# A change to a kernel

A Trainium2 kernel in raw Bass. Each change is traced through the code before it is run; then its result is given, and at the end why.

## The inputs

From the reference program:

~~~python
kernel_name = 'mk_macaron_d1_jaxref_r8_8325b7'
~~~

The reference program's inputs, by name, type and shape:

~~~text
L0_attn_x: float32 [32, 256, 128]
L0_attn_A_log: float32 [128, 16]
L0_attn_B_param: float32 [128, 16]
L0_attn_C_param: float32 [128, 16]
L0_attn_log_dt: float32 [128]
L0_attn_in_w: float32 [256, 128]
L0_attn_in_b: float32 [256]
L0_attn_out_w: float32 [128, 128]
L0_attn_out_b: float32 [128]
L0_attn_ln_g: float32 [128]
L0_attn_ln_b: float32 [128]
L0_ffn_gamma_x: float32 [128]
L0_ffn_gamma_slot: float32 [128]
L0_ffn_slot_embeds: float32 [8, 64, 128]
L0_ffn_w1: float32 [128, 512]
L0_ffn_w2: float32 [512, 128]
~~~

## The kernel

This version passes the check below. Parts that the changes do not touch are left out, as marked.

~~~python
import math
from contextlib import ExitStack
import concourse.bass as bass
from concourse import mybir
F32 = mybir.dt.float32
F32R = mybir.dt.float32r
F16 = mybir.dt.float16
BF16 = mybir.dt.bfloat16
ALU = mybir.AluOpType
ACT = mybir.ActivationFunctionType
AX = mybir.AxisListType.X
P = 128
LN_EPS = 1e-5
RMS_EPS = 1e-12
LOG_A_MIN = math.log(1e-8)
DT_MIN, DT_MAX = 1e-4, 1.0
CLIP = 10.0
HALF = 4096.0
WIDE = 32768.0
def macaron_kernel(nc, x_in, A_log, B_param, C_param, log_dt, in_w, in_b, out_w, out_b,
                   ln_g, ln_b, gamma_x, gamma_slot, slot_embeds, w1, w2, out):
    NB, SEQ, D = x_in.shape
    TT = SEQ // P
    NT = NB * TT
    NS = A_log.shape[1]
    SLOTS = slot_embeds.shape[0] * slot_embeds.shape[1]
    ST = SLOTS // P
    HID = w1.shape[1]
    HT = HID // P
    assert D == P and TT == 2 and ST == 4 and HT == 4 and NB % 2 == 0
    CH = 8
    NCH = D // CH
    RING = 6
    LAG0 = SEQ // 2 - 1
    KP = 384
    XCH = 8
    XB = NB // XCH
    x_dram = x_in.rearrange("b (h p) d -> p (b h) d", p=P)
    out_dram = out.rearrange("b (h p) d -> p (b h) d", p=P)
    resp_dram = nc.dram_tensor("resp_dram", [D, 2, KP], F16, kind="Internal")
    ctx = ExitStack()
    with ctx:
        def sb(name, shape, dt=F32, where=ctx):
            return where.enter_context(nc.sbuf_tensor(name, shape, dt))
        def psum(name, shape):
            return ctx.enter_context(nc.psum_tensor(name, shape, F32))
        def sem(name):
            return ctx.enter_context(nc.semaphore(name))
        x = sb("x", [P, NT, D])
        ident = sb("ident", [P, P])
# ... lines 51 to 80 left out
        upd = sb("upd", [P, TT, D])
        sig = sb("sig", [P, TT, D])
        rsig = sb("rsig", [P, TT, D])
        xn = sb("xn", [P, 2, TT, D + 1], F32)
        xTh = sb("xTh", [P, 2, SEQ], F32R)
        xTl = sb("xTl", [P, 2, SEQ], F32R)
        E_c = sb("E_c", [P, TT, SLOTS], F32)
        E_d = sb("E_d", [P, TT, SLOTS], F32)
        E_cTh = sb("E_cTh", [P, 2, ST, SEQ], F16)
        E_cTl = sb("E_cTl", [P, 2, ST, SEQ], F16)
        slots_n = sb("slots_n", [P, ST, D], F32)
        sTh = sb("sTh", [P, SLOTS], F32R)
        sTl = sb("sTl", [P, SLOTS], F32R)
        hT = sb("hT", [P, HT, SLOTS], F32)
        proch = sb("proch", [P, ST, D], F16)
        procl = sb("procl", [P, ST, D], F16)
        cscale = sb("cscale", [P, 1])
        colmax = sb("colmax", [P, ST], F32)
        ncolmax = sb("ncolmax", [P, ST], BF16)
        rowmax = sb("rowmax", [P, TT], F32)
        nrowmax = sb("nrowmax", [P, TT], F32)
        rowsum = sb("rowsum", [P, 2, TT], F32)
        rrow = sb("rrow", [P, TT], F32)
        hrrow = sb("hrrow", [P, 2, TT], F32)
        rslot = sb("rslot", [P, 2, 2], F32)
        setup = ExitStack()
        raw_w1 = sb("raw_w1", [P, HID], F32, setup)
        raw_se = sb("raw_se", [P, ST, D], F32, setup)
        raw_in = sb("raw_in", [P, 2, D], F32, setup)
# ... lines 110 to 156 left out
        oscale = sb("oscale", [P, 1], F32, setup)
        brep = sb("brep", [P, 2 * D], F32, setup)
        setup.close()
        toep = sb("toep", [P, RING, CH, 2, SEQ], F16)
        res, resb, yg, updc = xc, xm, mT[:, SEQ:].rearrange("p (h d) -> p h d", h=TT), sig
        bankL = psum("bankL", [P, TT, SLOTS])
        bankT = psum("bankT", [P, 2, 512])
        bankH = psum("bankH", [P, 2, 512])
        bankM = psum("bankM", [P, 2, 512])
        LT = bankT[:, :, :].rearrange("p a (s t) -> p (a s) t", t=SEQ)
        SC = 130
        slot_ps = bankH[:, :, 0:2 * SC].rearrange("p a (s c) -> p a s c", c=SC)
        w_se, w_g, w_w1, w_w2, w_ssm, w_io = (sem(n) for n in ("w_se", "w_g", "w_w1", "w_w2", "w_ssm", "w_io"))
        x_in_s = [sem(f"x_in{c}") for c in range(XCH)]
        consts = sem("consts")
        dve_seq = sem("dve_seq")
        pool_seq = sem("pool_seq")
        se_sum, se_floor, se_scale, se_row = (sem(n) for n in ("se_sum", "se_floor", "se_scale", "se_row"))
        seT_ps, se_s, w1h_s, w1_s = (sem(n) for n in ("seT_ps", "se_s", "w1h_s", "w1_s"))
        wsum_s, bound_ps, b2_s, rb_s, w2_s = (sem(n) for n in ("wsum_s", "bound_ps", "b2_s", "rb_s", "w2_s"))
        bias_s, ones_s, rstd_s, EcTh_s, proch_s = (sem(n) for n in ("bias_s", "ones_s", "rstd_s", "EcTh_s", "proch_s"))
        n2_s, nrm_s, in_row, inT_ps, mix_set = (sem(n) for n in ("n2_s", "nrm_s", "in_row", "inT_ps", "mix_set"))
        ssm_exp, logA_s, powers_s, cbs_s = (sem(n) for n in ("ssm_exp", "logA_s", "powers_s", "cbs_s"))
        resp_s = sem("resp_s")
        resp_out = sem("resp_out")
        toep_s = [sem(f"toep{c}") for c in range(RING)]
        bn_s, mv_s, var_s, scale_s = (sem(n) for n in ("bn_s", "mv_s", "var_s", "scale_s"))
        mbn_s, mag_s, mvar_s = (sem(n) for n in ("mbn_s", "mag_s", "mvar_s"))
        xn_s, xT_ps, xTh_s, xT_s = (sem(n) for n in ("xn_s", "xT_ps", "xTh_s", "xT_s"))
        LT_ps, L_ps, Ld_ps = (sem(n) for n in ("LT_ps", "L_ps", "Ld_ps"))
        cmax_s, ncmax_s, rmax_s, nrmax_s = (sem(n) for n in ("cmax_s", "ncmax_s", "rmax_s", "nrmax_s"))
        Ec_s, Ed_s, EcT_ps, EcT_s = (sem(n) for n in ("Ec_s", "Ed_s", "EcT_ps", "EcT_s"))
        rrow_s, hrrow_s = sem("rrow_s"), sem("hrrow_s")
        slots_ps, rslot_s, slots_s = (sem(n) for n in ("slots_ps", "rslot_s", "slots_s"))
        sT_ps, sTh_s, sT_s = (sem(n) for n in ("sT_ps", "sTh_s", "sT_s"))
        h_ps, gelu_s, proc_ps, proc_s = (sem(n) for n in ("h_ps", "gelu_s", "proc_ps", "proc_s"))
        out_ps, x_s = sem("out_ps"), sem("x_s")
        mscale_s, xc_s, xm_s, mT_ps, mT_s = (sem(n) for n in ("mscale_s", "xc_s", "xm_s", "mT_ps", "mT_s"))
        uz_ps, e_s, zc_s, uh_s, u_s = (sem(n) for n in ("uz_ps", "e_s", "zc_s", "uh_s", "u_s"))
# ... lines 196 to 201 left out
        def steps(eng, body, first, loop_from, loop_to, last):
            for i in range(first, loop_from):
                body(i, i % 2, lambda k, i=i: 0 <= i + k < NB)
            with eng.Fori(0, (loop_to - loop_from) // 2, 1) as j:
                for p in range(2):
                    body(j * 2 + (loop_from + p), (loop_from + p) % 2, lambda k: True)
            for i in range(loop_to, last + 1):
                body(i, i % 2, lambda k, i=i: 0 <= i + k < NB)
        def h_bank(k):
            return (bankH[:, 0, :], bankH[:, 1, :], bankM[:, 0, :], bankH[:, 0, :])[k]
        def i_is(i, n):
            return type(i) is int and i == n
        def tile(t, n=1):
            return x[:, bass.ds(t, n), :]
        FFN1 = dict(first=-3, loop_from=3, loop_to=NB - 3, last=NB + 2)
        FFN2 = dict(first=-4, loop_from=2, loop_to=NB - 4, last=NB - 1)
        CONV_ROUNDS = NCH // RING
        def split3(eng, out_ap, ah, al, bh, bl, stop=True, start=True):
            eng.matmul(out_ap, ah, bh, start=start, stop=False)
            eng.matmul(out_ap, ah, bl, start=False, stop=False)
            return eng.matmul(out_ap, al, bh, start=False, stop=stop)
        def toeplitz(s, c, part, lag):
            return toep[:, s, c, part, lag:lag + P]
        def u_part(part, b):
            v = u[:, :, part, :].rearrange("p c (h b) -> p h c b", h=2)
            return v[:, :, :, bass.ds(b, 1)].rearrange("p h c o -> p h (c o)")
        u32 = u[:, :, :, :].rearrange("p c s n -> p (c s n)").bitcast(F32).rearrange("p (c n) -> p c n", n=2 * NB)
        def y_of(c, n):
            return u32[:, bass.ds(c, n), :]
        def conv_bank(s):
            b = (bankH, bankM, bankL)[s // 2]
            return b[:, s % 2, :].rearrange("p (c n) -> p c n", n=2 * NB)
        def conv_rounds(eng, chunk):
            with eng.Fori(0, CONV_ROUNDS, 1) as j:
                for s in range(RING):
                    chunk(j * RING + s, s, j)
            for s in range(NCH - CONV_ROUNDS * RING):
                chunk(CONV_ROUNDS * RING + s, s, CONV_ROUNDS)
        @block.sync
        def _(sp):
            sp.dma_start(raw_se[:, :, :], slot_embeds.rearrange("e t d -> (e t) d")
                         .rearrange("(s p) d -> p s d", p=P)).then_inc(w_se, 16)
            for c in range(XCH):
# ... lines 245 to 252 left out
                if c == 1:
                    sp.dma_start(raw_in[:, :, :], in_w.rearrange("(r p) d -> p r d", p=P)).then_inc(w_io, 16)
                    for r in range(2):
                        sp.dma_start(inb[:, r:r + 1], in_b[r * P:(r + 1) * P].rearrange("(p o) -> p o", o=1))\
                          .then_inc(w_io, 16)
                    sp.dma_start(grow[:, :], ln_g.partition_broadcast(P)).then_inc(w_io, 16)
                    sp.dma_start(brow[:, :], ln_b.partition_broadcast(P)).then_inc(w_io, 16)
                    sp.dma_start(raw_out[:, :], out_w).then_inc(w_io, 16)
                    sp.dma_start(obias[:, :], out_b.partition_broadcast(P)).then_inc(w_io, 16)
            sp.wait_ge(resp_s, 4)
            sp.dma_start(resp_dram[:, :, :], respp[:, :, :]).then_inc(resp_out, 16)
            sp.wait_ge(resp_out, 16)
            sp.wait_ge(mix_set, 1)
            for c in range(NCH):
                s = c % RING
                if c >= RING:
                    sp.wait_ge(conv_ps, c - RING + 1)
                for part in range(2):
                    src = bass.AP(resp_dram, c * CH * 2 * KP + part * KP,
                                  [[1, P], [2 * KP, CH], [1, SEQ]])
                    sp.dma_start(toep[:, s, :, part, :], src).then_inc(toep_s[s], 16)
            with sp.Fori(0, NB // 2, 1) as j:
                sp.wait_ge(x_s, j * 2 + (NB + 2))
                sp.dma_start(out_dram[:, bass.ds(j * 4, 4), :], x[:, bass.ds(j * 4, 4), :]).then_inc(stored, 16)
            sp.wait_ge(stored, 16 * (NB // 2))
        @block.gpsimd
        def _(pool):
            pool.memset(ident[:, :], 0.0).then_inc(consts, 1)
            pool.memset(identb[:, :], 0.0).then_inc(consts, 1)
            pool.memset(flip[:, :], 0.0).then_inc(consts, 1)
            pool.wait_ge(consts, 3)
            for m in (ident, identb):
                pool.affine_select(out=m[:, :], in_=m[:, :], compare_op=ALU.not_equal, fill=1.0, base=0,
                                   pattern=[[-1, P]], channel_multiplier=1).then_inc(consts, 1)
            pool.affine_select(out=flip[:, :], in_=flip[:, :], compare_op=ALU.not_equal, fill=1.0, base=1 - P,
                               pattern=[[1, P]], channel_multiplier=1).then_inc(consts, 1)
            pool.iota(lags[:, :], pattern=[[1, SEQ]], base=0, channel_multiplier=0,
                      allow_small_or_imprecise_dtypes=True).then_inc(consts, 1)
            pool.memset(mhalf[:, :], -0.5).then_inc(consts, 1)
            pool.memset(half[:, :], 0.5).then_inc(consts, 1)
            pool.memset(mone[:, :], -1.0).then_inc(consts, 1)
            pool.wait_ge(consts, 10)
            count = [0]
            def link(ins):
                count[0] += 1
                ins.then_inc(pool_seq, 1)
                pool.wait_ge(pool_seq, count[0])
# ... lines 300 to 303 left out
            link(pool.tensor_scalar(logA[:, :], expA[:, :], dt[:, 0:1], -1.0, ALU.mult, ALU.mult))
            pool.tensor_scalar(logA[:, :], logA[:, :], LOG_A_MIN, 0.0, ALU.max, ALU.min).then_inc(logA_s, 1)
            def gains():
                link(pool.tensor_tensor(cb[:, :], Bp[:, :], Cp[:, :], ALU.mult))
# ... lines 308 to 318 left out
            def response(q):
                n = NS // 2
                pool.wait_ge(powers_s, (q + 1) * n)
                mine = powers[:, q * n:(q + 1) * n, :]
                link(pool.tensor_tensor(mine, mine, cb[:, q * n:(q + 1) * n].unsqueeze(2).to_broadcast([P, n, SEQ]),
                                        ALU.mult))
                while n > 1:
                    n //= 2
                    link(pool.tensor_tensor(mine[:, 0:n, :], mine[:, 0:n, :], mine[:, n:2 * n, :], ALU.add))
                if q == 1:
                    link(pool.tensor_tensor(resp[:, :], powers[:, 0, :], powers[:, NS // 2, :], ALU.add))
            def response_parts():
                pool.memset(respp[:, :, 0:LAG0], 0.0).then_inc(resp_s, 1)
                pool.memset(respp[:, :, LAG0 + SEQ:KP], 0.0).then_inc(resp_s, 1)
                pool.tensor_copy(respp[:, 0, LAG0:LAG0 + SEQ], resp[:, :]).then_inc(resp_s, 1)
                pool.wait_ge(resp_s, 3)
                pool.tensor_tensor(respp[:, 1, LAG0:LAG0 + SEQ], resp[:, :], respp[:, 0, LAG0:LAG0 + SEQ],
                                   ALU.subtract).then_inc(resp_s, 1)
            def centred(dst, b, done, value):
                t = b * TT
                pool.tensor_tensor(dst, tile(t, TT), nmean[:, bass.ds(t, TT)].unsqueeze(2).to_broadcast([P, TT, D]),
                                   ALU.add).then_inc(done, 1)
                pool.wait_ge(done, value)
            def ffn_scale(base, i, par, has):
                if has(3):
                    pool.wait_ge(var_s, i + (base + 4))
                    pool.tensor_tensor(scale_x[:, 1 - par, :], floor_var[:, 1 - par, :], mhalf[:, 0:TT], ALU.pow)\
                        .then_inc(scale_s, 1)
            def body1(i, par, has):
                if has(-2):
                    pool.wait_ge(mscale_s, i - 1)
                    if has(-3):
                        pool.wait_ge(mT_ps, i - 2)
                    centred(xc[:, :, :], i - 2, xc_s, i - 1)
                    pool.tensor_tensor(xm[:, :, :], xc[:, :, :], mix_scale[:, par, :].unsqueeze(2).to_broadcast([P, TT, D]),
                                       ALU.mult).then_inc(xm_s, 1)
                ffn_scale(0, i, par, has)
                if has(-1):
                    pool.wait_ge(mvar_s, 2 * i)
                    pool.tensor_tensor(mix_scale[:, 1 - par, :], mix_var[:, 0, 1 - par, :], mhalf[:, 0:TT],
                                       ALU.pow).then_inc(mscale_s, 1)
                    pool.tensor_tensor(rstd[:, bass.ds((i - 1) * TT, TT)], mix_var[:, 1, 1 - par, :], mhalf[:, 0:TT],
                                       ALU.pow).then_inc(rstd_s, 1)
                if i_is(i, -2):
                    gains()
                if i_is(i, -1):
                    pool.wait_ge(b2_s, 1)
                    pool.tensor_tensor(rb[:, :], b2[:, :], mhalf[:, 0:1], ALU.pow).then_inc(rb_s, 1)
                if i_is(i, 0):
                    pool.wait_ge(n2_s, 1)
                    pool.tensor_tensor(nrm[:, :], n2[:, :], mhalf[:, 0:1], ALU.pow).then_inc(nrm_s, 1)
                for q in range(2):
                    if i_is(i, q):
                        response(q)
                if i_is(i, 2):
                    response_parts()
            def residual(i, has):
                c = i + 4
                if has(3):
                    pool.wait_ge(upd_s, c)
                centred(res[:, :, :], c, rc_s, i + 5)
                pool.tensor_tensor(res2[:, :, :], res[:, :, :],
                                   rstd[:, bass.ds(c * TT, TT)].unsqueeze(2).to_broadcast([P, TT, D]),
                                   ALU.mult).then_inc(res_s, 1)
                pool.wait_ge(res_s, i + 5)
                pool.tensor_tensor(resb[:, :, :], res2[:, :, :], obias[:, :].unsqueeze(1).to_broadcast([P, TT, D]),
                                   ALU.add).then_inc(resb_s, 1)
            def body2(i, par, has):
                if i_is(i, -4):
# ... lines 388 to 397 left out
                    if not i_is(i, -4):
                        residual(i, has)
                ffn_scale(NB, i, par, has)
            steps(pool, body1, **FFN1)
            pool.wait_ge(mT_ps, NB)
            pool.wait_ge(rstd_s, NB)
            steps(pool, body2, **FFN2)
        @block.scalar
        def _(act):
# ... lines 407 to 426 left out
            def second_half(base, i):
                act.wait_ge(sT_ps, i + (base + 1))
                act.activation(sTh[:, :], bankM[:, 0, :], ACT.Copy).then_inc(sTh_s, 1)
                for k in range(HT):
                    act.wait_ge(h_ps, i * HT + (base * HT + k + 1))
                    act.activation(hT[:, k, :], h_bank(k), ACT.Gelu).then_inc(gelu_s, 1)
            def combine_weights(base, i, nxt):
                act.wait_ge(nrmax_s, i + (base + 2))
                for t in range(TT):
                    act.activation(E_c[:, t, :], bankL[:, t, :], ACT.Exp, bias=nrowmax[:, t:t + 1],
                                   accum_out=rowsum[:, nxt, t:t + 1]).then_inc(Ec_s, 1)
            def parts(base, i, nxt, has):
                if has(0):
                    act.wait_ge(proc_ps, i + (base + 1))
                    act.activation(proch[:, :, :].rearrange("p s d -> p (s d)"), bankH[:, 1, :], ACT.Copy)\
                       .then_inc(proch_s, 1)
                if has(1):
                    act.wait_ge(Ld_ps, i + (base + 2))
                    act.activation(E_d[:, :, :], bankL[:, :, :], ACT.Exp).then_inc(Ed_s, 1)
                    act.wait_ge(EcT_ps, i + (base + 2))
                    act.activation(E_cTh[:, nxt, :, :], LT, ACT.Copy, scale=HALF).then_inc(EcTh_s, 1)
            def body1(i, par, has):
                if has(0):
                    second_half(0, i)
                if has(1):
                    combine_weights(0, i, 1 - par)
                if has(-2):
                    act.wait_ge(mT_ps, i - 1)
                    act.activation(mT[:, :], bankH[:, 0, :], ACT.Copy).then_inc(mT_s, 1)
                parts(0, i, 1 - par, has)
                if has(-2):
                    uz = bankM[:, 0, :].rearrange("p (h r c) -> p h r c", h=2, r=2)
                    act.wait_ge(uz_ps, i - 1)
                    act.activation(u_part(0, i - 2), uz[:, :, 0, :], ACT.Copy).then_inc(uh_s, 1)
                    if has(-3):
                        act.wait_ge(e1_s, i - 2)
                    act.activation(sig[:, :, :], uz[:, :, 1, :], ACT.Exp, scale=-1.0).then_inc(e_s, 1)
                    act.activation(z[:, :, bass.ds(i - 2, 1), :].rearrange("p h o c -> p h (o c)"), uz[:, :, 1, :],
                                   ACT.Copy).then_inc(zc_s, 1)
            def body2(i, par, has):
                if has(0):
                    second_half(NB, i)
                if has(1):
                    combine_weights(NB, i, 1 - par)
                if has(4):
                    act.wait_ge(ygT_ps, i + 5)
                    act.activation(mT[:, 0:SEQ], bankH[:, 0, 0:SEQ], ACT.Copy).then_inc(ygT_s, 1)
                parts(NB, i, 1 - par, has)
            steps(act, body1, **FFN1)
            act.sem_inc(y_s, RING)
            def take_y(c, s, j):
                act.wait_ge(conv_ps, c + 1)
                act.activation(y_of(c * CH, CH), conv_bank(s), ACT.Copy).then_inc(y_s, 1)
# ... lines 480 to 482 left out
        def _(dve):
            count = [0]
            def link(ins):
                count[0] += 1
                ins.then_inc(dve_seq, 1)
                dve.wait_ge(dve_seq, count[0])
            for h in range(2):
                e = dve.memset(xn[:, h, :, D:D + 1], 1.0)
            dve.memset(ones[:, :], 1.0).then_inc(ones_s, 1)
            link(dve.memset(brep[:, 0:P], 0.0))
            link(dve.memset(brep[0:1, 0:P], 1.0))
# ... lines 494 to 498 left out
            dve.tensor_tensor(se_n[:, :, :], raw_se[:, :, :],
                              gslot[:, :].unsqueeze(1).to_broadcast([P, ST, D]), ALU.mult).then_inc(se_row, 1)
            dve.wait_ge(se_sum, 1)
            dve.tensor_scalar(ms[:, :], ss[:, :], 1.0 / D, RMS_EPS * RMS_EPS / D, ALU.mult, ALU.max).then_inc(se_floor, 1)
            def slots_scale():
                dve.wait_ge(se_row, 1)
                dve.wait_ge(se_scale, 1)
                for s in range(ST):
                    e = dve.tensor_scalar(se_n[:, s, :], se_n[:, s, :], sef[:, s:s + 1], None, ALU.mult)
                e.then_inc(se_row, 1)
            def slots_parts():
                dve.wait_ge(seT_ps, 1)
                link(dve.tensor_copy(seh[:, :], bankH[:, 0, :]))
                dve.tensor_tensor(sel[:, :], bankH[:, 0, :], seh[:, :].bitcast(F32), ALU.subtract).then_inc(se_s, 1)
            def w1_parts():
                dve.wait_ge(w_w1, 32)
                dve.wait_ge(w1h_s, 1)
                link(dve.tensor_scalar(w1g[:, :], raw_w1[:, :], gxcol[:, 0:1], None, ALU.mult))
                dve.tensor_tensor(w1l[:, :], w1g[:, :], w1h[:, :].bitcast(F32), ALU.subtract).then_inc(w1_s, 1)
            def in_rows():
                dve.wait_ge(w_io, 112)
                link(dve.tensor_tensor(inw[:, :, :], raw_in[:, :, :],
                                       brow[:, :].unsqueeze(1).to_broadcast([P, 2, D]), ALU.mult))
                link(dve.reduce_sum(bias[:, :], inw[:, :, :], AX))
                link(dve.tensor_tensor(bias[:, :], bias[:, :], inb[:, :], ALU.add))
                link(dve.tensor_tensor(inw[:, :, :], raw_in[:, :, :],
                                       grow[:, :].unsqueeze(1).to_broadcast([P, 2, D]), ALU.mult))
                link(dve.tensor_tensor(insq[:, 0, :], inw[:, 0, :], inw[:, 0, :], ALU.mult))
                link(dve.reduce_sum(n2[:, :], insq[:, 0, :], AX))
                dve.tensor_scalar(n2[:, :], n2[:, :], float(D) * 1.01, 1e-30, ALU.mult, ALU.max).then_inc(n2_s, 1)
# ... lines 529 to 541 left out
            def in_parts():
                dve.wait_ge(inT_ps, 1)
                link(dve.tensor_copy(brep[:, :], bankH[:, 0, 0:2 * D]))
                dve.tensor_copy(inT[:, :], bankM[:, 0, 0:2 * D])
                dve.tensor_scalar(outT[:, :], bankM[:, 0, 2 * D:3 * D], oscale[:, 0:1], None, ALU.mult)\
                   .then_inc(bias_s, 1)
            def bias_parts():
                link(dve.tensor_copy(binh[:, :], brep[:, :]))
                link(dve.tensor_tensor(brep[:, :], brep[:, :], binh[:, :].bitcast(F32), ALU.subtract))
                dve.tensor_copy(binh[64:P, :], brep[64:P, :]).then_inc(mix_set, 1)
            def proc_bound():
                dve.wait_ge(bound_ps, 1)
                link(dve.reduce_max(w2max[:, :], bankH[:, 1, 0:D], AX))
                link(dve.tensor_tensor(b2[:, :], w2max[:, :], bankH[:, 1, D:D + 1], ALU.mult))
                dve.tensor_scalar(b2[:, :], b2[:, :], D * 1.01 / (WIDE * WIDE), 1e-30, ALU.mult, ALU.max)\
                   .then_inc(b2_s, 1)
            def w2_scale():
                dve.wait_ge(rb_s, 1)
                dve.wait_ge(w_w2, 16)
                dve.tensor_scalar(w2s[:, :, :], raw_w2[:, :, :], rb[:, 0:1], None, ALU.mult).then_inc(w2_s, 1)
                link(dve.reciprocal(bscale[:, :], rb[:, :]))
                link(dve.tensor_scalar(cscale[:, :], bscale[:, :], 0.5 / HALF, None, ALU.mult))
            def silu_z(i):
                z_b = z[:, :, bass.ds(i - 3, 1), :].rearrange("p h o c -> p h (o c)")
                dve.wait_ge(e1_s, i - 2)
                dve.reciprocal(rsig[:, :, :], upd[:, :, :]).then_inc(sig_s, 1)
                dve.wait_ge(sig_s, i - 2)
                dve.wait_ge(zc_s, i - 2)
                dve.tensor_tensor(z_b, z_b, rsig[:, :, :], ALU.mult).then_inc(z_s, 1)
            def ffn_body(base, i, par, has):
                first = base == 0
                nxt = 1 - par
                if has(1):
# ... lines 575 to 578 left out
                    dve.wait_ge(L_ps, i + (base + 2))
                    dve.reduce_max(rowmax[:, :], bankL[:, :, :], AX).then_inc(rmax_s, 1)
                    dve.wait_ge(LT_ps, i + (base + 2))
                    dve.reduce_max(colmax[:, :], LT, AX).then_inc(cmax_s, 1)
                    dve.wait_ge(rmax_s, i + (base + 2))
                    dve.tensor_scalar(nrowmax[:, :], rowmax[:, :], -1.0, None, ALU.mult).then_inc(nrmax_s, 1)
                    dve.wait_ge(cmax_s, i + (base + 2))
                    dve.tensor_scalar(ncolmax[:, :], colmax[:, :], -1.0, None, ALU.mult).then_inc(ncmax_s, 1)
                elif first and has(-1):
                    dve.wait_ge(x_s, i)
                elif not first and has(3):
# ... lines 590 to 592 left out
                if has(2):
                    dve.wait_ge(xT_ps, i + (base + 3))
                    dve.tensor_copy(xTh[:, par, :], bankM[:, 1, 0:SEQ]).then_inc(xTh_s, 1)
                    dve.wait_ge(xTh_s, i + (base + 3))
                    dve.tensor_tensor(xTl[:, par, :], bankM[:, 1, 0:SEQ], xTh[:, par, :].bitcast(F32),
# ... lines 598 to 645 left out
                if has(3):
                    dve.wait_ge(mv_s, i + (base + 4))
                    dve.tensor_scalar(floor_var[:, nxt, :], mean_var[:, nxt, :, 1],
                                      LN_EPS * RMS_EPS * RMS_EPS / D, None, ALU.max).then_inc(var_s, 1)
                if again:
                    dve.wait_ge(mag_s, i)
                    dve.tensor_scalar(mix_var[:, 0, nxt, :], new_mv[:, :, 1], 1.0 + LN_EPS, LN_EPS * LN_EPS,
                                      ALU.mult, ALU.add)
                    dve.tensor_scalar(mix_var[:, 1, nxt, :], new_mv[:, :, 1], LN_EPS, None, ALU.add).then_inc(mvar_s, 1)
                    dve.tensor_scalar(nmean[:, bass.ds((i - 1) * TT, TT)], new_mv[:, :, 0], -1.0, None, ALU.mult)\
                       .then_inc(mvar_s, 1)
                if first and i_is(i, 1):
                    in_parts()
                if first and has(-2):
                    uz = bankM[:, 0, :].rearrange("p (h r c) -> p h r c", h=2, r=2)
                    dve.wait_ge(uh_s, i - 1)
                    dve.wait_ge(zc_s, i - 1)
                    dve.tensor_tensor(u_part(1, i - 2), uz[:, :, 0, :], u_part(0, i - 2), ALU.subtract).then_inc(u_s, 1)
                side = not first and has(4)
                if side:
                    dve.wait_ge(resb_s, i + 5)
                    dve.wait_ge(o_ps, i + 5)
                    dve.tensor_tensor(upd[:, :, :], bankM[:, 0, 0:SEQ].rearrange("p (h d) -> p h d", h=2),
                                      resb[:, :, :], ALU.add).then_inc(upd_s, 1)
                if first and i_is(i, -1):
                    w2_scale()
                if has(1):
                    dve.wait_ge(Ec_s, i * TT + (base + 2) * TT)
                    dve.reciprocal(rrow[:, :], rowsum[:, nxt, :]).then_inc(rrow_s, 1)
                if side:
                    dve.wait_ge(upd_s, i + 5)
                    dve.tensor_scalar(updc[:, :, :], upd[:, :, :], CLIP, -CLIP, ALU.min, ALU.max).then_inc(updc_s, 1)
                if has(1):
                    dve.wait_ge(rrow_s, i + (base + 2))
                    dve.tensor_scalar(hrrow[:, nxt, :], rrow[:, :], cscale[:, 0:1], None, ALU.mult).then_inc(hrrow_s, 1)
                    dve.wait_ge(slots_ps, i + (base + 2))
                    dve.reciprocal(rslot[:, :, :], slot_ps[:, :, :, D]).then_inc(rslot_s, 1)
                if side:
                    dve.wait_ge(updc_s, i + 5)
                    dve.tensor_tensor(tile((i + 4) * TT, TT), tile((i + 4) * TT, TT), updc[:, :, :], ALU.add)\
                       .then_inc(mixed, 1)
                if has(1):
                    dve.wait_ge(rslot_s, i + (base + 2))
                    dve.tensor_tensor(slots_n[:, :, :].rearrange("p (a s) d -> p a s d", a=2), slot_ps[:, :, :, 0:D],
                                      rslot[:, :, :].unsqueeze(3).to_broadcast([P, 2, 2, D]), ALU.mult)\
                       .then_inc(slots_s, 1)
                if has(1):
                    dve.wait_ge(EcTh_s, i + (base + 2))
                    dve.scalar_tensor_tensor(out=E_cTl[:, nxt, :, :], in0=LT, scalar=HALF, in1=E_cTh[:, nxt, :, :],
                                             op0=ALU.mult, op1=ALU.subtract).then_inc(EcT_s, 1)
                if has(1):
                    dve.wait_ge(sTh_s, i + (base + 2))
                    dve.tensor_tensor(sTl[:, :], bankM[:, 0, :], sTh[:, :].bitcast(F32), ALU.subtract).then_inc(sT_s, 1)
                if has(3):
                    dve.wait_ge(scale_s, i + (base + 4))
# ... lines 701 to 719 left out
        def _(pe):
            def combine(par, t):
                dst = bankM[:, 1, t * D:(t + 1) * D]
                for s in range(ST):
                    eh, el = (m[:, par, s, t * P:(t + 1) * P] for m in (E_cTh, E_cTl))
                    pe.matmul(dst, eh, proch[:, s, :], start=(s == 0), stop=False)
                    pe.matmul(dst, eh, procl[:, s, :], start=False, stop=False)
                    e = pe.matmul(dst, el, proch[:, s, :], start=False, stop=(s == ST - 1))
                return e
            def set_up_slots():
                pe.wait_ge(se_row, 2)
                for s in range(ST):
                    e = pe.transpose(bankH[:, 0, s * P:(s + 1) * P], se_n[:, s, :], ident[:, :])
                e.then_inc(seT_ps, 1)
                pe.wait_ge(ones_s, 1)
                pe.wait_ge(wsum_s, 2)
                for k in range(HT):
                    pe.matmul(bankH[:, 1, 0:D], ones[:, :], w2sq[:, k, :], start=(k == 0), stop=(k == HT - 1))
                pe.matmul(bankH[:, 1, D:D + 1], ones[:, :], w1sum[:, :], start=True, stop=True).then_inc(bound_ps, 1)
            def set_up_mixer():
                pe.wait_ge(in_row, 1)
                pe.wait_ge(w_io, 112)
                for r in range(2):
                    pe.transpose(bankM[:, 0, r * D:(r + 1) * D], inw[:, r, :], ident[:, :])
                    pe.matmul(bankH[:, 0, r * D:(r + 1) * D], bias[:, r:r + 1].to_broadcast([P, P]), ident[:, :],
                              start=True, stop=True)
                pe.transpose(bankM[:, 0, 2 * D:3 * D], raw_out[:, :], ident[:, :]).then_inc(inT_ps, 1)
            def ffn_body(base, i, par, has):
                first = base == 0
                nxt = 1 - par
                side = has(-2) if first else has(4)
                n_side = i - 1 if first else i + 5
                if has(0):
                    pe.wait_ge(slots_s, i + (base + 1))
                    if first and has(-3):
                        pe.wait_ge(u_s, i - 2)
                    if not first:
                        pe.wait_ge(upd_s, min(i + 4, NB) if type(i) is int else i + 4)
                    for s in range(ST):
                        e = pe.transpose(bankM[:, 0, s * P:(s + 1) * P], slots_n[:, s, :], ident[:, :])
                    e.then_inc(sT_ps, 1)
                if has(1):
                    pe.wait_ge(xT_s, i + (base + 2))
# ... lines 763 to 774 left out
                if has(0):
# ... lines 776 to 779 left out
                    for k in range(HT):
                        if k == 3:
                            pe.wait_ge(gelu_s, i * HT + (base * HT + 1))
                        split3(pe, h_bank(k), w1h[:, k * P:(k + 1) * P], w1l[:, k * P:(k + 1) * P],
                               sTh[:, :], sTl[:, :]).then_inc(h_ps, 1)
                if has(2):
                    pe.wait_ge(xn_s, i + (base + 3))
                    if has(-1):
                        pe.wait_ge(x_s, i + base)
                    if has(1):
                        pe.wait_ge(xT_s, i + (base + 2))
                    for t in range(TT):
                        e = pe.transpose(bankM[:, 1, t * P:(t + 1) * P], xn[:, par, t, 0:D], ident[:, :])
                    e.then_inc(xT_ps, 1)
                if first and i_is(i, -2):
                    set_up_slots()
                if has(0):
                    for k in range(2):
                        pe.wait_ge(gelu_s, i * HT + (base * HT + 2 + k))
                        project(k)
                if side:
                    if has(0):
                        pe.wait_ge(gelu_s, i * HT + (base * HT + HT))
                    if first:
                        pe.wait_ge(xm_s, n_side)
# ... lines 805 to 851 left out
                        e = pe.matmul(bankM[:, 0, t * D:(t + 1) * D], mT[:, t * P:(t + 1) * P], outT[:, :],
                                      start=True, stop=True)
                    e.then_inc(o_ps, 1)
                if has(1):
                    pe.wait_ge(Ed_s, i + (base + 2))
                    if has(0):
                        pe.wait_ge(proc_s, i + (base + 1))
                    if first and i_is(i, -1):
                        pe.wait_ge(b2_s, 1)
                    if first and i_is(i, 1):
                        pe.wait_ge(bias_s, 1)
                    if side:
                        pe.wait_ge(mT_s if first else ygT_s, n_side)
                    for s in range(ST):
                        for t in range(TT):
                            e = pe.matmul(slot_ps[:, s // 2, s % 2, 0:D + 1], E_d[:, t, s * P:(s + 1) * P],
                                          xn[:, nxt, t, :], start=(t == 0), stop=(t == TT - 1))
                    e.then_inc(slots_ps, 1)
                if has(0):
                    pe.wait_ge(proc_s, i + (base + 1))
                    if has(2):
                        pe.wait_ge(xT_s, i + (base + 3))
                    combine(par, 0)
                    combine(par, 1).then_inc(out_ps, 1)
            def project(k):
                for s in range(ST):
                    e = pe.matmul(bankH[:, 1, s * D:(s + 1) * D], hT[:, k, s * P:(s + 1) * P], w2s[:, k, :],
                                  start=(k == 0 and s == 0), stop=(k == HT - 1), skip_group_check=True)
                return e
            pe.wait_ge(consts, 10)
            steps(pe, lambda i, par, has: ffn_body(0, i, par, has), **FFN1)
            pe.wait_ge(u_s, NB)
            pe.wait_ge(x_s, NB)
            def convolve(g, s, j):
# ... lines 886 to 903 left out
_INS = ['L0_attn_x', 'L0_attn_A_log', 'L0_attn_B_param', 'L0_attn_C_param', 'L0_attn_log_dt', 'L0_attn_in_w',
        'L0_attn_in_b', 'L0_attn_out_w', 'L0_attn_out_b', 'L0_attn_ln_g', 'L0_attn_ln_b', 'L0_ffn_gamma_x',
        'L0_ffn_gamma_slot', 'L0_ffn_slot_embeds', 'L0_ffn_w1', 'L0_ffn_w2']
def kernel(**inputs):
# ... lines 908 to 913 left out
    for name in _INS:
        a = _np.ascontiguousarray(inputs[name])
        arrays[f"in_{name}"] = a
        args.append(nc.dram_tensor(f"in_{name}", a.shape, _mybir.dt.from_np(a.dtype), kind="ExternalInput").ap())
    args.append(nc.dram_tensor("out_x", inputs['L0_attn_x'].shape, _mybir.dt.from_np(_np.dtype("float32")),
# ... lines 919 to 922 left out
~~~

## The check

Each version is built for the chip and then run in the instruction-level simulator with its race detector on. The run must end, and the outputs must be finite and agree with the reference within bounds. A version can fail by a data race, a semaphore race, a deadlock, NaN or inf, wrong values, a read of memory that it has not written, or a refusal by the build. The simulator fills memory that was never written with NaN and refuses most reads of bytes that still belong to an earlier tile.

## Change 1, to the kernel above

~~~diff
--- before.py
+++ after.py
@@ -17,6 +17,8 @@
 CLIP = 10.0
 HALF = 4096.0
 WIDE = 32768.0
+SHIFT = math.log(HALF)
+ROUND = 2.0 ** -8
 def macaron_kernel(nc, x_in, A_log, B_param, C_param, log_dt, in_w, in_b, out_w, out_b,
                    ln_g, ln_b, gamma_x, gamma_slot, slot_embeds, w1, w2, out):
     NB, SEQ, D = x_in.shape
@@ -30,7 +32,8 @@
     assert D == P and TT == 2 and ST == 4 and HT == 4 and NB % 2 == 0
     CH = 8
     NCH = D // CH
-    RING = 6
+    RING = 8
+    EARLY = 5
     LAG0 = SEQ // 2 - 1
     KP = 384
     XCH = 8
@@ -81,28 +84,37 @@
         upd = sb("upd", [P, TT, D])
         sig = sb("sig", [P, TT, D])
         rsig = sb("rsig", [P, TT, D])
-        xn = sb("xn", [P, 2, TT, D + 1], F32)
+        xn = sb("xn", [P, 2, TT, D], F32)
+        xnh = sb("xnh", [P, 2, TT, D + 1], F16)
+        xnl = sb("xnl", [P, 2, TT, D], F16)
         xTh = sb("xTh", [P, 2, SEQ], F32R)
         xTl = sb("xTl", [P, 2, SEQ], F32R)
         E_c = sb("E_c", [P, TT, SLOTS], F32)
-        E_d = sb("E_d", [P, TT, SLOTS], F32)
-        E_cTh = sb("E_cTh", [P, 2, ST, SEQ], F16)
-        E_cTl = sb("E_cTl", [P, 2, ST, SEQ], F16)
         slots_n = sb("slots_n", [P, ST, D], F32)
         sTh = sb("sTh", [P, SLOTS], F32R)
         sTl = sb("sTl", [P, SLOTS], F32R)
-        hT = sb("hT", [P, HT, SLOTS], F32)
         proch = sb("proch", [P, ST, D], F16)
         procl = sb("procl", [P, ST, D], F16)
+        zero = sb("zero", [P, TT])
         cscale = sb("cscale", [P, 1])
         colmax = sb("colmax", [P, ST], F32)
         ncolmax = sb("ncolmax", [P, ST], BF16)
+        ncm = sb("ncm", [P, 2, ST], F32)
         rowmax = sb("rowmax", [P, TT], F32)
         nrowmax = sb("nrowmax", [P, TT], F32)
         rowsum = sb("rowsum", [P, 2, TT], F32)
         rrow = sb("rrow", [P, TT], F32)
         hrrow = sb("hrrow", [P, 2, TT], F32)
         rslot = sb("rslot", [P, 2, 2], F32)
+        ffn = ExitStack()
+        E_d = sb("E_d", [P, TT, SLOTS], F32, ffn)
+        E_dh = sb("E_dh", [P, TT, SLOTS], F16, ffn)
+        E_dl = sb("E_dl", [P, TT, SLOTS], F16, ffn)
+        E_cTh = sb("E_cTh", [P, 2, ST, SEQ], F16, ffn)
+        E_cTl = sb("E_cTl", [P, 2, ST, SEQ], F16, ffn)
+        hT = sb("hT", [P, HT, SLOTS], F32, ffn)
+        ffn.close()
+        toep_late = sb("toep_late", [P, RING - EARLY, CH, 2, SEQ], F16)
         setup = ExitStack()
         raw_w1 = sb("raw_w1", [P, HID], F32, setup)
         raw_se = sb("raw_se", [P, ST, D], F32, setup)
@@ -157,7 +169,7 @@
         oscale = sb("oscale", [P, 1], F32, setup)
         brep = sb("brep", [P, 2 * D], F32, setup)
         setup.close()
-        toep = sb("toep", [P, RING, CH, 2, SEQ], F16)
+        toep_early = sb("toep_early", [P, EARLY, CH, 2, SEQ], F16)
         res, resb, yg, updc = xc, xm, mT[:, SEQ:].rearrange("p (h d) -> p h d", h=TT), sig
         bankL = psum("bankL", [P, TT, SLOTS])
         bankT = psum("bankT", [P, 2, 512])
@@ -174,6 +186,8 @@
         se_sum, se_floor, se_scale, se_row = (sem(n) for n in ("se_sum", "se_floor", "se_scale", "se_row"))
         seT_ps, se_s, w1h_s, w1_s = (sem(n) for n in ("seT_ps", "se_s", "w1h_s", "w1_s"))
         wsum_s, bound_ps, b2_s, rb_s, w2_s = (sem(n) for n in ("wsum_s", "bound_ps", "b2_s", "rb_s", "w2_s"))
+        Edh_s, Edl_s, xnp_s, ncm_s = (sem(n) for n in ("Edh_s", "Edl_s", "xnp_s", "ncm_s"))
+        xnh_s = sem("xnh_s")
         bias_s, ones_s, rstd_s, EcTh_s, proch_s = (sem(n) for n in ("bias_s", "ones_s", "rstd_s", "EcTh_s", "proch_s"))
         n2_s, nrm_s, in_row, inT_ps, mix_set = (sem(n) for n in ("n2_s", "nrm_s", "in_row", "inT_ps", "mix_set"))
         ssm_exp, logA_s, powers_s, cbs_s = (sem(n) for n in ("ssm_exp", "logA_s", "powers_s", "cbs_s"))
@@ -220,8 +234,10 @@
             eng.matmul(out_ap, ah, bh, start=start, stop=False)
             eng.matmul(out_ap, ah, bl, start=False, stop=False)
             return eng.matmul(out_ap, al, bh, start=False, stop=stop)
+        def toep_slot(s):
+            return toep_early[:, s, :, :, :] if s < EARLY else toep_late[:, s - EARLY, :, :, :]
         def toeplitz(s, c, part, lag):
-            return toep[:, s, c, part, lag:lag + P]
+            return toep_slot(s)[:, c, part, lag:lag + P]
         def u_part(part, b):
             v = u[:, :, part, :].rearrange("p c (h b) -> p h c b", h=2)
             return v[:, :, :, bass.ds(b, 1)].rearrange("p h c o -> p h (c o)")
@@ -229,7 +245,7 @@
         def y_of(c, n):
             return u32[:, bass.ds(c, n), :]
         def conv_bank(s):
-            b = (bankH, bankM, bankL)[s // 2]
+            b = (bankH, bankM, bankL, bankT)[s // 2]
             return b[:, s % 2, :].rearrange("p (c n) -> p c n", n=2 * NB)
         def conv_rounds(eng, chunk):
             with eng.Fori(0, CONV_ROUNDS, 1) as j:
@@ -265,12 +281,14 @@
             sp.wait_ge(mix_set, 1)
             for c in range(NCH):
                 s = c % RING
+                if c == EARLY:
+                    sp.wait_ge(out_ps, NB)
                 if c >= RING:
                     sp.wait_ge(conv_ps, c - RING + 1)
                 for part in range(2):
                     src = bass.AP(resp_dram, c * CH * 2 * KP + part * KP,
                                   [[1, P], [2 * KP, CH], [1, SEQ]])
-                    sp.dma_start(toep[:, s, :, part, :], src).then_inc(toep_s[s], 16)
+                    sp.dma_start(toep_slot(s)[:, :, part, :], src).then_inc(toep_s[s], 16)
             with sp.Fori(0, NB // 2, 1) as j:
                 sp.wait_ge(x_s, j * 2 + (NB + 2))
                 sp.dma_start(out_dram[:, bass.ds(j * 4, 4), :], x[:, bass.ds(j * 4, 4), :]).then_inc(stored, 16)
@@ -291,7 +309,8 @@
             pool.memset(mhalf[:, :], -0.5).then_inc(consts, 1)
             pool.memset(half[:, :], 0.5).then_inc(consts, 1)
             pool.memset(mone[:, :], -1.0).then_inc(consts, 1)
-            pool.wait_ge(consts, 10)
+            pool.memset(zero[:, :], 0.0).then_inc(consts, 1)
+            pool.wait_ge(consts, 11)
             count = [0]
             def link(ins):
                 count[0] += 1
@@ -344,6 +363,17 @@
                     pool.wait_ge(var_s, i + (base + 4))
                     pool.tensor_tensor(scale_x[:, 1 - par, :], floor_var[:, 1 - par, :], mhalf[:, 0:TT], ALU.pow)\
                         .then_inc(scale_s, 1)
+            def xn_parts(base, i, par, has):
+                if has(3):
+                    nxt = 1 - par
+                    pool.wait_ge(xn_s, i + (base + 4))
+                    if has(1):
+                        pool.wait_ge(slots_ps, i + (base + 2))
+                    pool.tensor_tensor(xnh[:, nxt, :, 0:D], xn[:, nxt, :, :],
+                                       zero[:, :].unsqueeze(2).to_broadcast([P, TT, D]), ALU.add).then_inc(xnh_s, 1)
+                    pool.wait_ge(xnh_s, i + (base + 4))
+                    pool.tensor_tensor(xnl[:, nxt, :, :], xn[:, nxt, :, :], xnh[:, nxt, :, 0:D], ALU.subtract)\
+                        .then_inc(xnp_s, 1)
             def body1(i, par, has):
                 if has(-2):
                     pool.wait_ge(mscale_s, i - 1)
@@ -372,6 +402,7 @@
                         response(q)
                 if i_is(i, 2):
                     response_parts()
+                xn_parts(0, i, par, has)
             def residual(i, has):
                 c = i + 4
                 if has(3):
@@ -398,6 +429,7 @@
                     if not i_is(i, -4):
                         residual(i, has)
                 ffn_scale(NB, i, par, has)
+                xn_parts(NB, i, par, has)
             steps(pool, body1, **FFN1)
             pool.wait_ge(mT_ps, NB)
             pool.wait_ge(rstd_s, NB)
@@ -442,7 +474,9 @@
                        .then_inc(proch_s, 1)
                 if has(1):
                     act.wait_ge(Ld_ps, i + (base + 2))
-                    act.activation(E_d[:, :, :], bankL[:, :, :], ACT.Exp).then_inc(Ed_s, 1)
+                    act.activation(E_dh[:, :, :], bankL[:, :, :], ACT.Exp).then_inc(Edh_s, 1)
+                    for t in range(TT):
+                        act.activation(E_d[:, t, :], bankL[:, t, :], ACT.Exp).then_inc(Ed_s, 1)
                     act.wait_ge(EcT_ps, i + (base + 2))
                     act.activation(E_cTh[:, nxt, :, :], LT, ACT.Copy, scale=HALF).then_inc(EcTh_s, 1)
             def body1(i, par, has):
@@ -487,7 +521,7 @@
                 ins.then_inc(dve_seq, 1)
                 dve.wait_ge(dve_seq, count[0])
             for h in range(2):
-                e = dve.memset(xn[:, h, :, D:D + 1], 1.0)
+                e = dve.memset(xnh[:, h, :, D:D + 1], 1.0)
             dve.memset(ones[:, :], 1.0).then_inc(ones_s, 1)
             link(dve.memset(brep[:, 0:P], 0.0))
             link(dve.memset(brep[0:1, 0:P], 1.0))
@@ -583,7 +617,11 @@
                     dve.wait_ge(rmax_s, i + (base + 2))
                     dve.tensor_scalar(nrowmax[:, :], rowmax[:, :], -1.0, None, ALU.mult).then_inc(nrmax_s, 1)
                     dve.wait_ge(cmax_s, i + (base + 2))
-                    dve.tensor_scalar(ncolmax[:, :], colmax[:, :], -1.0, None, ALU.mult).then_inc(ncmax_s, 1)
+                    for k, slack in enumerate((ROUND, -ROUND)):
+                        e = dve.tensor_scalar(ncm[:, k, :], colmax[:, :], -1.0 - slack, SHIFT, ALU.mult, ALU.add)
+                    e.then_inc(ncm_s, 1)
+                    dve.wait_ge(ncm_s, i + (base + 2))
+                    dve.tensor_tensor(ncolmax[:, :], ncm[:, 0, :], ncm[:, 1, :], ALU.min).then_inc(ncmax_s, 1)
                 elif first and has(-1):
                     dve.wait_ge(x_s, i)
                 elif not first and has(3):
@@ -656,17 +694,21 @@
                        .then_inc(mvar_s, 1)
                 if first and i_is(i, 1):
                     in_parts()
-                if first and has(-2):
-                    uz = bankM[:, 0, :].rearrange("p (h r c) -> p h r c", h=2, r=2)
-                    dve.wait_ge(uh_s, i - 1)
-                    dve.wait_ge(zc_s, i - 1)
-                    dve.tensor_tensor(u_part(1, i - 2), uz[:, :, 0, :], u_part(0, i - 2), ALU.subtract).then_inc(u_s, 1)
                 side = not first and has(4)
                 if side:
                     dve.wait_ge(resb_s, i + 5)
                     dve.wait_ge(o_ps, i + 5)
                     dve.tensor_tensor(upd[:, :, :], bankM[:, 0, 0:SEQ].rearrange("p (h d) -> p h d", h=2),
                                       resb[:, :, :], ALU.add).then_inc(upd_s, 1)
+                if has(1):
+                    for t in range(TT):
+                        dve.wait_ge(Ed_s, i * TT + ((base + 1) * TT + 1 + t))
+                        dve.tensor_tensor(E_dl[:, t, :], E_d[:, t, :], E_dh[:, t, :], ALU.subtract).then_inc(Edl_s, 1)
+                if first and has(-2):
+                    uz = bankM[:, 0, :].rearrange("p (h r c) -> p h r c", h=2, r=2)
+                    dve.wait_ge(uh_s, i - 1)
+                    dve.wait_ge(zc_s, i - 1)
+                    dve.tensor_tensor(u_part(1, i - 2), uz[:, :, 0, :], u_part(0, i - 2), ALU.subtract).then_inc(u_s, 1)
                 if first and i_is(i, -1):
                     w2_scale()
                 if has(1):
@@ -686,9 +728,10 @@
                        .then_inc(mixed, 1)
                 if has(1):
                     dve.wait_ge(rslot_s, i + (base + 2))
-                    dve.tensor_tensor(slots_n[:, :, :].rearrange("p (a s) d -> p a s d", a=2), slot_ps[:, :, :, 0:D],
-                                      rslot[:, :, :].unsqueeze(3).to_broadcast([P, 2, 2, D]), ALU.mult)\
-                       .then_inc(slots_s, 1)
+                    for a in range(2):
+                        dve.tensor_tensor(slots_n[:, 2 * a:2 * a + 2, :], slot_ps[:, a, :, 0:D],
+                                          rslot[:, a, :].unsqueeze(2).to_broadcast([P, 2, D]), ALU.mult)\
+                           .then_inc(slots_s, 1)
                 if has(1):
                     dve.wait_ge(EcTh_s, i + (base + 2))
                     dve.scalar_tensor_tensor(out=E_cTl[:, nxt, :, :], in0=LT, scalar=HALF, in1=E_cTh[:, nxt, :, :],
@@ -750,12 +793,13 @@
                 side = has(-2) if first else has(4)
                 n_side = i - 1 if first else i + 5
                 if has(0):
-                    pe.wait_ge(slots_s, i + (base + 1))
                     if first and has(-3):
                         pe.wait_ge(u_s, i - 2)
                     if not first:
                         pe.wait_ge(upd_s, min(i + 4, NB) if type(i) is int else i + 4)
                     for s in range(ST):
+                        if s % 2 == 0:
+                            pe.wait_ge(slots_s, i * 2 + (base * 2 + 1 + s // 2))
                         e = pe.transpose(bankM[:, 0, s * P:(s + 1) * P], slots_n[:, s, :], ident[:, :])
                     e.then_inc(sT_ps, 1)
                 if has(1):
@@ -789,7 +833,7 @@
                     if has(1):
                         pe.wait_ge(xT_s, i + (base + 2))
                     for t in range(TT):
-                        e = pe.transpose(bankM[:, 1, t * P:(t + 1) * P], xn[:, par, t, 0:D], ident[:, :])
+                        e = pe.transpose(bankM[:, 1, t * P:(t + 1) * P], xn[:, par, t, :], ident[:, :])
                     e.then_inc(xT_ps, 1)
                 if first and i_is(i, -2):
                     set_up_slots()
@@ -852,8 +896,18 @@
                         e = pe.matmul(bankM[:, 0, t * D:(t + 1) * D], mT[:, t * P:(t + 1) * P], outT[:, :],
                                       start=True, stop=True)
                     e.then_inc(o_ps, 1)
-                if has(1):
-                    pe.wait_ge(Ed_s, i + (base + 2))
+                def slots_passes(parts, first_pass, last_pass):
+                    for s in range(ST):
+                        dst = slot_ps[:, s // 2, s % 2, :]
+                        for n, (ed, xp, cols) in enumerate(parts):
+                            for t in range(TT):
+                                e = pe.matmul(dst[:, 0:cols], ed[:, t, s * P:(s + 1) * P], xp[:, nxt, t, :],
+                                              start=(first_pass and s % 2 == 0 and n == 0 and t == 0),
+                                              stop=(last_pass and t == TT - 1), skip_group_check=True)
+                    return e
+                if has(1):
+                    pe.wait_ge(Edh_s, i + (base + 2))
+                    pe.wait_ge(xnp_s, i + (base + 2))
                     if has(0):
                         pe.wait_ge(proc_s, i + (base + 1))
                     if first and i_is(i, -1):
@@ -862,16 +916,16 @@
                         pe.wait_ge(bias_s, 1)
                     if side:
                         pe.wait_ge(mT_s if first else ygT_s, n_side)
-                    for s in range(ST):
-                        for t in range(TT):
-                            e = pe.matmul(slot_ps[:, s // 2, s % 2, 0:D + 1], E_d[:, t, s * P:(s + 1) * P],
-                                          xn[:, nxt, t, :], start=(t == 0), stop=(t == TT - 1))
-                    e.then_inc(slots_ps, 1)
+                    slots_passes(((E_dh, xnh, D + 1), (E_dh, xnl, D)), True, False)
                 if has(0):
                     pe.wait_ge(proc_s, i + (base + 1))
                     if has(2):
                         pe.wait_ge(xT_s, i + (base + 3))
                     combine(par, 0)
+                if has(1):
+                    pe.wait_ge(Edl_s, i * TT + ((base + 2) * TT))
+                    slots_passes(((E_dl, xnh, D + 1),), False, True).then_inc(slots_ps, 1)
+                if has(0):
                     combine(par, 1).then_inc(out_ps, 1)
             def project(k):
                 for s in range(ST):
~~~

### Trace

1. Hunks in order.
 - Constants SHIFT = ln 4096 and ROUND = 2^-8.
 - RING goes from 6 to 8, and EARLY = 5 is new.
 - xn loses its ones column. New buffers: xnh (F16, D+1 wide), xnl, zero, ncm, E_dh and E_dl.
 - E_d, E_dh, E_dl, E_cTh, E_cTl and hT move to a scope `ffn`, closed before `toep_late` (3 slots). `toep_early` (5 slots) overlays `setup`.
 - Five new semaphores.
 - conv_bank gains bankT.
 - SP waits `out_ps, NB` at c == 5.
 - Pool: zero memset, consts up to 11, and xn_parts in both bodies.
 - ACT: E_dh, then E_d in two halves, so Ed_s counts 2 per tile.
 - DVE: ncm pair and min, E_dl subtract, u_part(1) moved later, slots_n in halves (slots_s counts 2 per tile).
 - PE: half-wise slots_s waits, three-product slot matmuls in two passes around combine(par, 0).

2. Space. A toep slot is 8·2·256·2 = 8192 bytes per partition. The `ffn` scope is E_d 4096 + E_dh 2048 + E_dl 2048 + E_cTh 4096 + E_cTl 4096 + hT 8192 = 24576, exactly the 3·8192 of `toep_late`. New permanent bytes: xnh 1032, xnl 1024, E_dh and E_dl 4096, zero 8, ncm 32, less 16 for xn, about 6.2 KB. The `toep` over `setup` shrinks from 49152 to 40960. If setup is smaller than that, the total falls; if it is larger than 49152, the total rises by 6.2 KB. Part of setup is left out, so no total can be formed.

3. Does toep_late overwrite live FFN1 data? Early chunks c = 0..4 wait only for resp_s, resp_out and mix_set, as before, over a smaller part of the setup region. Chunk 5 waits `out_ps, NB`, incremented by combine(par, 1) of tile NB-1. Before it PE passed Edl_s (DVE finished with E_d and E_dh), gelu_s (hT written), and its own reads of E_cTh, E_cTl and hT come earlier in its queue; the PSUM page of the Trainium skill says matmuls complete in program order. DVE's read of E_cTh precedes sT_s in DVE order, and split3's sTl depends on that. All users are behind the wait.

4. Does FFN2 overwrite toep_late while the convolution reads it? ACT writes E_dh only after take_y, which waits `conv_ps, c + 1` for each chunk up to 15. DVE's E_dl follows Ed_s, E_cTl follows EcTh_s, and hT is ACT's. Can out_ps pass NB early? FFN2's combines come after the convolution, which needs toep_late, so it cannot.

5. Ring arithmetic. NCH = 16, so CONV_ROUNDS = 2 and the tail is empty. c = 8 waits conv_ps 1, c = 15 waits conv_ps 8, matching slot reuse. `act.sem_inc(y_s, RING)` gives 8 credits for 8 banks. bankT's last FFN1 readers are ACT EcTh and DVE E_cTl at i = NB-2, both before sT_s, which PE consumed. Could FFN2's LT at i = -1 hit bankT before chunks 14 and 15 are drained? ygT at i = -4 needs y across all channels, hence all take_y. The waits in convolve and in the head of body2 are left out.

6. xn_parts. At trip i it writes tile i+3 in slot 1 - par, where tile i+1 lies. `slots_ps, i + base + 2` is tile i+1's count, so PE has finished reading. i = -3 and -2 have no has(1) and touch fresh slots. For FFN2 at i = -3, tile 0 takes count NB+1; Pool had already waited `mT_ps, NB`, which follows all FFN1 slot matmuls on PE. Pool-to-Pool: the GPSIMD page of the Trainium skill says the cores are not ordered by program order; `pool.wait_ge(xnh_s, ...)` stands between the write and the read.

7. Is xn overwritten by DVE while Pool still reads it? DVE writes tile i+3 at the end of trip i, after waiting slots_ps i+2. PE's slots for tile i+1 waited xnp_s i+2, so Pool's two reads of that slot are finished. The ones column of xnh is a DVE memset before ones_s, which PE waits at i = -2, before the first slots at i = -1.

8. Is there a wait cycle through Pool? Trip i ends on xn_s i+4 (DVE's end of trip i, needing scale_s that Pool gave earlier in trip i) and slots_ps i+2 (PE trip i, needing xnp_s from Pool trip i-2). PE's side work in trip i needs xm_s or Pool's work from the start of trip i. DVE's Edl needs ACT's Ed_s, which needs Ld_ps, issued by PE earlier than the slots. In FFN2 DVE's preceding upd needs o_ps, issued before the slots too. No edge closes a cycle, in the printed lines.

9. PSUM accumulation. slot_ps puts s = 0, 1 in bank 0 of bankH and s = 2, 3 in bank 1. start is true only for s even, n = 0, t = 0. By the PSUM page of the Trainium skill it clears the bits of the whole bank, so s odd overwrites on its first matmul in disjoint columns 130..258. Widths: xnh 129, xnl 128, then E_dl·xnh 129. Between the two passes PE issues only combine(par, 0), in bankM. The denominator column gets E_dh + E_dl, which is consistent with the numerator.

10. bankL reuse. The old wait `Ed_s, i + base + 2` kept bankL until ACT had read it. Now Edh_s admits pass one, and Edl_s at (i+base+2)·2 covers both E_d halves before the next trip's L. Any left-out use of Ed_s or slots_s under the old counts cannot be seen.

11. DVE counts: Ed_s waits i·2 + (base+1)·2 + 1 + t; for base 0, i = -1 these are 1 and 2. slots_s on PE for tile 0: 1 and 2. Both match. The removed early slots_s wait: PE's transposes write bankM bank 0, whose readers are behind u_s or upd_s, while DVE's second half reads bankH bank 1, a different bank. in_parts at i = 1 precedes both slots_s increments.

12. consts: PE still waits 10 while Pool now gives 11. The 10th is mone, after ident, and PE never reads zero. The extra increment comes from the same queue. Pool itself waits 11 before using zero.

13. Range. min of the two ncm values is SHIFT - cm - |cm|/256. BF16 rounding moves it by at most about 2^-9 of its size, so exp stays near 4096·1.02, below the F16 limit of 65504. The offset is common to a slot's column and cancels in rslot. Two F16 parts leave an error near 2^-22.

14. Operands: Pool reads only SBUF. DVE's halves each take one PSUM input. The F16 pairs on PE agree in dtype. The min writes BF16 in SBUF, as the old line did.

15. Weighing. The riskiest new access is the DMA into toep_late over FFN1's buffers, closed by `sp.wait_ge(out_ps, NB)`; next is xnh's reuse, closed by the slots_ps wait. What remains is the setup size and left-out waits on Ed_s, slots_s and y_s. The forecast is a pass.

Verdict before the run: it passes the check (chance of passing: 75 in 100).

### Result

The version passed the check.

## Why change 1 passed

A near version produced NaN or inf:

~~~text
NonfiniteError: proch has 94 nonfinite elements, 0.1434326171875%
~~~

From that version to this one:

~~~diff
--- before.py
+++ after.py
@@ -903,5 +903,5 @@
                             for t in range(TT):
                                 e = pe.matmul(dst[:, 0:cols], ed[:, t, s * P:(s + 1) * P], xp[:, nxt, t, :],
-                                              start=(first_pass and n == 0 and t == 0),
+                                              start=(first_pass and s % 2 == 0 and n == 0 and t == 0),
                                               stop=(last_pass and t == TT - 1), skip_group_check=True)
                     return e
~~~

The fragile place is the split accumulation in `slots_passes`. `slot_ps` puts s = 0, 1 in bank 0 of `bankH` and s = 2, 3 in bank 1, and the `E_dl` pass adds to every s only after all four have had their `E_dh` passes. The deciding rule is on the PSUM page of the Trainium skill: a start matmul clears the written bits of the whole 2 KiB bank in the quadrants it writes, not just its own columns, and a later matmul overwrites where the bit is clear.

`s % 2 == 0` gives one start per bank. The odd s find clear bits in columns 130..258, overwrite, then accumulate, so pass two adds everywhere.

In the near version s = 1 and s = 3 also start, which clears the bits of s = 0 and s = 2. Pass two then overwrites those sums with `E_dl`·`xnh` alone. Column D, the denominator, becomes a sum of signed rounding residues that can be tiny or zero; `rslot` takes its reciprocal. Likely that is how 94 of the 65536 elements of `proch`, an F16 buffer, went nonfinite; the message names only `proch`, and the step of overflow is not shown.

The kernel before the change used `start=(t == 0)` for every s safely, because each s finished before the next started.

On a chip. No chip run of this version is shown, and a pass in the simulator leaves that open.

The trace in hindsight. Step 9 decided it: one start per bank, odd s overwriting on clear bits, nothing else in that bank between the passes. Step 15 named other accesses as riskiest.

Step 13 is false: "at most about 2^-9 of its size". BF16 keeps 8 significant bits, so rounding reaches 2^-8, which is what `ROUND` covers. The excess left is at most about 8.32/256 = 0.0325, so the peak is at most near 4096·1.033, not "4096·1.02"; still far below 65504.

The pass settles the doubts on setup size (step 2) and on left-out waits (steps 5, 10, 15). Steps 5, 7 and 13 rested partly on left-out lines: convolve and the head of body2, the write of `xn`, the use of `ncolmax`.

To carry over. When an accumulation is split into passes interleaved over several column groups of one PSUM bank, check that only the first matmul in that bank carries start, since start clears the bits of the whole bank in the quadrants written.
